# # Macaron layer kernel: gate broadcasts deferred into the next expert step, second half-batch normalisation moved into the stage and its routing moved later, and the recurrence split into increment and scan passes

A Trainium2 kernel in raw Bass, reviewed for correctness before it was run.

## The reference

~~~python
import numpy as np
import jax
import jax.numpy as jnp
def _softmax(x, axis=-1):
    return jax.nn.softmax(x, axis=axis)
def _gelu(x):
    return jax.nn.gelu(x, approximate=True)
def _silu(x):
    return jax.nn.silu(x)
def _sigmoid(x):
    return jax.nn.sigmoid(x)
def _layernorm(x, axis=-1, eps=1e-05):
    m = jnp.mean(x, axis=axis, keepdims=True)
    v = jnp.var(x, axis=axis, keepdims=True)
    return (x - m) / jnp.sqrt(v + eps)
def _scatter_add(tgt, idx, src, axis=0):
    return tgt.at[idx].add(src)
def _segment_sum(src, seg, n):
    return jax.ops.segment_sum(src, seg, n)
kernel_name = 'mk_macaron_d1_jaxref_r8_d4d0e9'
def setup_inputs(seed: int=0):
    np.random.seed(seed)
    _w = jnp.asarray
    def _L0_attn_setup():
        import jax, jax.numpy as jnp
        import numpy as np
        EPS = 1e-05
        key = jax.random.key(seed)
        ks = jax.random.split(key, 16)
        B, T, D = (8, 256, 128)
        Hh, KD, VD, LR, GLR = (4, 64, 128, 32, 64)
        s = 0.02
        w = lambda k, shape: jax.random.normal(k, shape, jnp.float32) * s
        return {'hidden_states': jax.random.normal(ks[0], (B, T, D), jnp.float32), 'mu_x': w(ks[1], (D,)), 'W_x1': w(ks[2], (5 * LR, D)), 'W_x2': w(ks[3], (D, 5 * LR)), 'x_bias': jnp.zeros((5, D), jnp.float32), 'W_r': w(ks[4], (KD, D)), 'W_k': w(ks[5], (KD, D)), 'W_v': w(ks[6], (VD, D)), 'W_g': w(ks[7], (VD, D)), 'A_w': w(ks[8], (GLR, D)), 'B_w': w(ks[9], (KD, GLR)), 'b_w': jnp.zeros((KD,), jnp.float32), 'bonus': w(ks[10], (Hh, KD // Hh)), 'gn_weight': jnp.ones((VD,), jnp.float32), 'gn_bias': jnp.zeros((VD,), jnp.float32), 'W_o': w(ks[11], (D, VD))}
    _L0_attn_in = _L0_attn_setup()
    def _L0_ffn_setup():
        import jax, jax.numpy as jnp
        import numpy as np
        B, N, C, F, E, K = (2, 256, 128, 512, 8, 2)
        key = jax.random.key(seed)
        k = jax.random.split(key, 6)
        xavier1 = float(np.sqrt(6.0 / (C + F)))
        xavier2 = float(np.sqrt(6.0 / (F + C)))
        return {'x': jax.random.normal(k[0], (B, N, C), dtype=jnp.float32), 'router_w': jax.random.normal(k[1], (E, C), dtype=jnp.float32) * 0.01, 'w1': jax.random.uniform(k[2], (E, F, C), dtype=jnp.float32, minval=-xavier1, maxval=xavier1), 'b1': jnp.zeros((E, F), dtype=jnp.float32), 'w2': jax.random.uniform(k[3], (E, C, F), dtype=jnp.float32, minval=-xavier2, maxval=xavier2), 'b2': jnp.zeros((E, C), dtype=jnp.float32)}
    _L0_ffn_in = _L0_ffn_setup()
    _d = {'L0_attn_hidden_states': _L0_attn_in['hidden_states'], 'L0_attn_mu_x': _L0_attn_in['mu_x'], 'L0_attn_W_x1': _L0_attn_in['W_x1'], 'L0_attn_W_x2': _L0_attn_in['W_x2'], 'L0_attn_x_bias': _L0_attn_in['x_bias'], 'L0_attn_W_r': _L0_attn_in['W_r'], 'L0_attn_W_k': _L0_attn_in['W_k'], 'L0_attn_W_v': _L0_attn_in['W_v'], 'L0_attn_W_g': _L0_attn_in['W_g'], 'L0_attn_A_w': _L0_attn_in['A_w'], 'L0_attn_B_w': _L0_attn_in['B_w'], 'L0_attn_b_w': _L0_attn_in['b_w'], 'L0_attn_bonus': _L0_attn_in['bonus'], 'L0_attn_gn_weight': _L0_attn_in['gn_weight'], 'L0_attn_gn_bias': _L0_attn_in['gn_bias'], 'L0_attn_W_o': _L0_attn_in['W_o'], 'L0_ffn_router_w': _L0_ffn_in['router_w'], 'L0_ffn_w1': _L0_ffn_in['w1'], 'L0_ffn_b1': _L0_ffn_in['b1'], 'L0_ffn_w2': _L0_ffn_in['w2'], 'L0_ffn_b2': _L0_ffn_in['b2']}
    _x0 = _d['L0_attn_hidden_states']
    _d['L0_attn_hidden_states'] = jax.random.normal(jax.random.fold_in(jax.random.key(seed), 1), (2, 1024, 128), dtype=_x0.dtype)
    del _x0
    return _d
def reference(L0_attn_hidden_states, L0_attn_mu_x, L0_attn_W_x1, L0_attn_W_x2, L0_attn_x_bias, L0_attn_W_r, L0_attn_W_k, L0_attn_W_v, L0_attn_W_g, L0_attn_A_w, L0_attn_B_w, L0_attn_b_w, L0_attn_bonus, L0_attn_gn_weight, L0_attn_gn_bias, L0_attn_W_o, L0_ffn_router_w, L0_ffn_w1, L0_ffn_b1, L0_ffn_w2, L0_ffn_b2):
    def _L0_attn_ref(hidden_states, mu_x, W_x1, W_x2, x_bias, W_r, W_k, W_v, W_g, A_w, B_w, b_w, bonus, gn_weight, gn_bias, W_o):
        import jax, jax.numpy as jnp
        import numpy as np
        EPS = 1e-05
        B, T, D = hidden_states.shape
        Hh = bonus.shape[0]
        x = hidden_states
        shifted = jnp.pad(x, ((0, 0), (1, 0), (0, 0)))[:, :T]
        delta = shifted - x
        lr = W_x1.shape[0] // 5
        z = jnp.tanh((x + delta * mu_x) @ W_x1.T).reshape(B, T, 5, lr)
        mus = jnp.einsum('blnr,dnr->blnd', z, W_x2.reshape(D, 5, lr)) + x_bias
        r_mu, w_mu, k_mu, v_mu, g_mu = (mus[:, :, i] for i in range(5))
        r = (x + delta * r_mu) @ W_r.T
        w = jnp.tanh((x + delta * w_mu) @ A_w.T) @ B_w.T + b_w
        k = (x + delta * k_mu) @ W_k.T
        v = (x + delta * v_mu) @ W_v.T
        g = (x + delta * g_mu) @ W_g.T
        K = W_r.shape[0] // Hh
        V = W_v.shape[0] // Hh
        r = r.reshape(B, T, Hh, K)
        k = k.reshape(B, T, Hh, K)
        w = -jnp.exp(w.reshape(B, T, Hh, K))
        v = v.reshape(B, T, Hh, V)
        u = bonus
        def step(S, inp):
            q_t, k_t, v_t, w_t = inp
            kv = k_t[..., :, None] * v_t[..., None, :]
            o_t = jnp.einsum('bhk,bhkv->bhv', q_t, S + u[None, :, :, None] * kv)
            S = jnp.exp(w_t)[..., None] * S + kv
            return (S, o_t)
        S0 = jnp.zeros((B, Hh, K, V), dtype=x.dtype)
        xs = (jnp.swapaxes(r, 0, 1), jnp.swapaxes(k, 0, 1), jnp.swapaxes(v, 0, 1), jnp.swapaxes(w, 0, 1))
        _, o = jax.lax.scan(step, S0, xs)
        o = jnp.swapaxes(o, 0, 1)
        mean = o.mean(-1, keepdims=True)
        var = o.var(-1, keepdims=True)
        o = (o - mean) / jnp.sqrt(var + EPS)
        o = o.reshape(B, T, Hh * V) * gn_weight + gn_bias
        o = o * jax.nn.silu(g)
        return o @ W_o.T
    def _L0_ffn_ref(x, router_w, w1, b1, w2, b2):
        import jax, jax.numpy as jnp
        import numpy as np
        B, N, C, F, E, K = (2, 256, 128, 512, 8, 2)
        Bb, Nn, Cc = x.shape
        x_flat = x.reshape(-1, Cc)
        logits = jnp.einsum('tc,ec->te', x_flat, router_w)
        probs = jax.nn.softmax(logits, axis=-1)
        top_w, top_idx = jax.lax.top_k(probs, K)
        top_w = top_w / (jnp.sum(top_w, axis=-1, keepdims=True) + 1e-09)
        h = jnp.einsum('tc,efc->tef', x_flat, w1) + b1[None]
        h = jax.nn.relu(h)
        y = jnp.einsum('tef,ecf->tec', h, w2) + b2[None]
        sel = jnp.take_along_axis(y, top_idx[:, :, None], axis=1)
        out = jnp.einsum('tkc,tk->tc', sel, top_w)
        return out.reshape(Bb, Nn, Cc)
    x = L0_attn_hidden_states
    x = x + 0.5 * _L0_ffn_ref(_layernorm(x, axis=-1), L0_ffn_router_w, L0_ffn_w1, L0_ffn_b1, L0_ffn_w2, L0_ffn_b2)
    x = x + _L0_attn_ref(_layernorm(x, axis=-1), L0_attn_mu_x, L0_attn_W_x1, L0_attn_W_x2, L0_attn_x_bias, L0_attn_W_r, L0_attn_W_k, L0_attn_W_v, L0_attn_W_g, L0_attn_A_w, L0_attn_B_w, L0_attn_b_w, L0_attn_bonus, L0_attn_gn_weight, L0_attn_gn_bias, L0_attn_W_o)
    x = x + 0.5 * _L0_ffn_ref(_layernorm(x, axis=-1), L0_ffn_router_w, L0_ffn_w1, L0_ffn_b1, L0_ffn_w2, L0_ffn_b2)
    return x
_drawn_inputs = setup_inputs
def setup_inputs(seed=0):
    import zlib
    import numpy as np
    out = dict(_drawn_inputs(seed))
    spreads = {'L0_attn_x_bias': (0.0, 0.379),
     'L0_attn_b_w': (0.0, 0.8),
     'L0_attn_gn_weight': (1.0, 0.6),
     'L0_attn_gn_bias': (0.0, 0.8),
     'L0_ffn_b1': (0.0, 0.1),
     'L0_ffn_b2': (0.0, 0.1)}
    factors = {'L0_attn_mu_x': 8.0,
     'L0_attn_W_x1': 8.0,
     'L0_attn_W_x2': 8.0,
     'L0_attn_A_w': 8.0,
     'L0_attn_B_w': 8.0,
     'L0_attn_bonus': 8.0}
    for name, (base, spread) in spreads.items():
        noise = np.random.default_rng([zlib.crc32(name.encode()), seed]).standard_normal(out[name].shape)
        drawn = base * np.exp(spread * noise) if base else spread * noise
        out[name] = jnp.asarray(drawn.astype(out[name].dtype))
    for name, factor in factors.items():
        out[name] = (out[name] * factor).astype(out[name].dtype)
    return out
~~~

## The kernel before

This version passed the check below.

Parts that the change does not touch are left out, as marked.

~~~python
from contextlib import ExitStack
import concourse.bass as bass
from concourse import mybir
ALU = mybir.AluOpType
ACT = mybir.ActivationFunctionType
AX = mybir.AxisListType
F32 = mybir.dt.float32
F32R = mybir.dt.float32r
P = 128
NB = 2
NT = 512
E, FC = 8, 4
STEPS = NB * E
KD, NH, NV = 16, 4, 32
NG, VG = 2, 16
BH = NB * NH
EPS = 1e-5
STAGES = [(0, None), (1, 0), (0, 1), (1, None)]
LN_FFN = [0, 2, 6, 10]
LN_ATT = [4, 8]
MIX = [(1, 0), (0, 0), (2, 0), (1, 1), (0, 1), (2, 1), (3, 0), (4, 0), (4, 1), (3, 1)]
MIX_AT = {0: (0, 3), 2: (3, 6), 3: (6, 9), 5: (9, 10)}
T_AN, T_Z, T_MUS, T_PR, T_SC, T_PO = 3, 11, 14, 20, 28, 51
SN, SD = 3, 2
H32, HS, QS, SS = 4, 6, 8, 4
C_ID, C_RED, C_CEN, C_AVG, C_BET, C_TIE = 0, 128, 256, 512, 640, 768
C_SEL = C_TIE + 64
C_ALL = C_SEL + VG * P
W_X1, W_X2, W_X2B, W_R, W_K, W_A, W_B = 0, 160, 288, 416, 480, 544, 608
W_V = 672
W_G = W_V + NG * NB * P
W_O = W_G + NG * NB * P
W_RT = W_O + NG * NB * P
W_B1, W_B2 = W_RT + E, W_RT + E + E * FC
W_MU, W_XB = W_B2 + E, W_B2 + E + 1
W_BW, W_U, W_GW, W_GB = W_XB + 5, W_XB + 6, W_XB + 7, W_XB + 7 + NG
W_ALL = W_GB + NG
def program(nc, xT_in, wexp_in, small_in, const_in, out):
    with ExitStack() as ctx:
        def sb(name, shape, dt=F32):
            return ctx.enter_context(nc.sbuf_tensor(name, shape, dt))
        def sem(name):
            return ctx.enter_context(nc.semaphore(name))
# ... lines 44 to 50 left out
        S = pool_a[:, 4 * NT:4 * NT + SS * (NT + 1)].rearrange("p (a n) -> p a n", a=SS)
        whi = sb("whi", [P, E, 2, FC, P], F32R)
        wlo = sb("wlo", [P, E, 2, FC, P], F32R)
        small = sb("small", [P, W_ALL])
        const = sb("const", [P, C_SEL])
# ... lines 56 to 72 left out
        G = sb("G", [P, 2, NT])
# ... lines 74 to 85 left out
        sg = sb("sg", [P, NG, NT])
        carry = sb("carry", [P, NV])
        U = [ctx.enter_context(nc.psum_tensor(f"U{i}", [P, NT], F32)) for i in range(3)]
        Y = [ctx.enter_context(nc.psum_tensor(f"Y{i}", [P, NT], F32)) for i in range(2)]
        R = [ctx.enter_context(nc.psum_tensor(f"R{i}", [P, NT], F32)) for i in range(2)]
        OB = ctx.enter_context(nc.psum_tensor("OB", [P, NT], F32))
        A = R + [OB]
        ident = const[:, C_ID:C_ID + P]
        tie = const[:, C_TIE:C_TIE + 64].rearrange("p (t e) -> p t e", e=E)
        def w(at, n, rows=slice(0, P)):
            return small[rows, at:at + n]
        x_in, w_in, small_l, const_l, sel_l = sem("x_in"), [sem("w_in0"), sem("w_in1")], sem("small_in"), sem("const_in"), sem("sel_in")
        whi_s, wlo_s, sel_r, rw_r, setup, out_done = sem("w_hi"), sem("w_lo"), sem("sel_r"), sem("rw_r"), sem("setup"), sem("out_done")
        ln_src, ln_var, ln_std, ln_nrm, ln_T = (sem(n) for n in ("ln_src", "ln_var", "ln_std", "ln_nrm", "ln_T"))
        xn_hi, xn_lo, xa_rdy = sem("xn_hi"), sem("xn_lo"), sem("xa_rdy")
        lg, lg_sub, p_exp, gates = sem("logits"), sem("logits_sub"), sem("p_exp"), sem("gates")
        up, h_f, h_lo, down = sem("up"), sem("h_f"), sem("h_lo"), sem("down")
        g_T, g_c, comb, acc = sem("g_T"), sem("g_c"), sem("comb"), sem("acc")
        dch, pch = sem("dve_chain"), sem("carry_r")
        xa_zero, xa_prev, xm_r, z_p, z_r, mus, mterm, u_r = (sem(n) for n in ("xa_zero", "xa_prev", "xm_r", "z_p", "z_r", "mus", "mterm", "u_r"))
# ... lines 106 to 112 left out
        def _(sp):
# ... lines 114 to 122 left out
                    sp.dma_start(small[:, :], small_in).then_inc(small_l, 16)
            sp.dma_start(sel_raw, const_in[:, C_SEL:C_ALL]).then_inc(sel_l, 16)
            sp.wait_ge(x_in, 16)
            sp.dma_start(xT[:, 1, :, :], xi[:, 1]).then_inc(x_in, 16)
            ov = out.rearrange("p (h b n) -> p h b n", h=2, b=NB)
            for s in (2, 3):
                for b in range(NB):
                    sp.wait_ge(acc, s * STEPS + (b + 1) * E)
                    sp.dma_start(ov[:, s - 2, b], xT[:, s - 2, b, :]).then_inc(out_done, 16)
            sp.wait_ge(out_done, 64)
        @block.tensor
        def _(pe):
            mm = pe.matmul
            def ffn_up(s, i, f):
                b, e = divmod(i, E)
                g = s * STEPS + i
                n = g * FC + f
                item = 5 * g + f
                if item >= 3:
                    wait_u(item - 3)
                if f == 0 and i % E == 0:
                    pe.wait_ge(xn_hi, 2 * s + b + 1)
                    pe.wait_ge(xn_lo, 2 * s + b + 1)
                if s == 0 and f == 0 and b == 0:
                    pe.wait_ge(whi_s, e + 1)
                    pe.wait_ge(wlo_s, e + 1)
                dst = U[item % 3][:, :]
                mm(dst, wlo[:, e, 0, f, :], xhi[:, b, :], start=True, stop=False)
                mm(dst, whi[:, e, 0, f, :], xlo[:, b, :], start=False, stop=False)
                mm(dst, whi[:, e, 0, f, :], xhi[:, b, :], start=False, stop=True).then_inc(up, 1)
            def wait_u(item):
                g, f = divmod(item, 5)
                if f < FC:
                    pe.wait_ge(h_f, g * FC + f + 1)
                else:
                    pe.wait_ge(g_c, g + 1)
            def ffn_down(g, f):
                e, n = g % E, g * FC + f
                if f == 0 and g >= 2:
                    pe.wait_ge(comb, g - 1)
                pe.wait_ge(h_lo, n + 1)
                dst = Y[g % 2][:, :]
                mm(dst, wlo[:, e, 1, f, :], hhi[:, n % HS, :], start=(f == 0), stop=False)
                mm(dst, whi[:, e, 1, f, :], hlo[:, n % HS, :], start=False, stop=False)
                mm(dst, whi[:, e, 1, f, :], hhi[:, n % HS, :], start=False, stop=(f == FC - 1)).then_inc(down, 1)
            def gates_out(s, i):
                b, e = divmod(i, E)
                item = 5 * (s * STEPS + i) + FC
                wait_u(item - 3)
                pe.wait_ge(gates, 2 * s + b + 1)
                for t in range(4):
                    last = pe.transpose(U[item % 3][:, t * P:(t + 1) * P], gate[:, 4 * b + t, e:e + 1].to_broadcast([P, P]), ident)
                last.then_inc(g_T, 1)
            def to_tokens(bank, half, b):
                for t in range(4):
                    last = pe.transpose(A[bank][:, t * P:(t + 1) * P], xT[:, half, b, t * P:(t + 1) * P], ident)
                last.then_inc(ln_src, 1)
            def to_channels(k, bank):
                pe.wait_ge(ln_nrm, k + 1)
                for t in range(4):
                    last = pe.transpose(A[bank][:, t * P:(t + 1) * P], xnt[:, k % 2 * 4 + t, :], ident)
                last.then_inc(ln_T, 1)
            def prep_src(s, b):
                if s == 1:
                    pe.wait_ge(x_in, 32)
                    pe.wait_ge(xn_lo, b + 1)
                if s >= 2:
                    pe.wait_ge(yo_r, NG * (s - 1))
                    pe.wait_ge(x_att, NB * (s - 1) if b else NB * (s - 2) + 1)
                to_tokens(1 - b, STAGES[s][0], b)
            def logits(s, b):
# ... lines 194 to 197 left out
                if 2 * s + b > 0:
                    pe.wait_ge(lg_sub, 2 * s + b)
                if s >= 2:
                    pe.wait_ge(x_att, NB * (s - 2) + 1)
                for t in range(4):
                    dst = A[2][:, (4 * b + t) * E:(4 * b + t + 1) * E]
                    for n, (x, r) in enumerate(((xlo, 1), (xlo, 0), (xhi, 1), (xhi, 0))):
                        last = mm(dst, x[:, b, t * P:(t + 1) * P], rwh[:, r, :], start=(n == 0), stop=(n == 3))
                last.then_inc(lg, 1)
            def z_of(h, n):
                if n < NB:
                    if n == 0:
                        pe.wait_ge(xm_r, h + 1)
                    else:
                        pe.wait_ge(xa_rdy, 2 * h + 1)
                    mm(A[1 + n][:, :], w(W_X1, P), xm[:, n, :], start=True, stop=True).then_inc(z_p, 1)
                else:
                    pe.wait_ge(xa_rdy, 2 * h + 2)
                    for b in range(NB):
                        last = mm(A[0][32 * b:32 * b + 32, :], w(W_X1 + P, 32), xm[:, b, :], start=True, stop=True)
                    last.then_inc(z_p, 1)
            def mus_of(h, n):
                i, b = MIX[n]
                if n < 3:
                    pe.wait_ge(z_r, 3 * h + 3)
                else:
                    pe.wait_ge(mterm, 10 * h + n - 2)
                if i < 4:
                    mm(A[(n + 1) % 3][:, :], w(W_X2, P, slice(32 * i, 32 * i + 32)), z0[32 * i:32 * i + 32, b, :],
                       start=True, stop=True).then_inc(mus, 1)
                else:
                    mm(A[(n + 1) % 3][:, :], w(W_X2B, P, slice(32 * b, 32 * b + 32)), z1[32 * b:32 * b + 32, :],
                       start=True, stop=True).then_inc(mus, 1)
# ... lines 231 to 238 left out
            def v_spread(h, m):
                g, j = order(m)
                if m >= 2:
                    pe.wait_ge(kv_r, h * NV + m - 1)
                else:
                    pe.wait_ge(sg_r, NG * h + (2 if m == 0 else 1))
                    pe.wait_ge(sel_r, 1)
                    pe.wait_ge(vlo_r, NG * (h + 1))
                mm(A[m % 2][:, :], sel[:, j, :], vlo[:, g, :], start=True, stop=False)
                mm(A[m % 2][:, :], sel[:, j, :], vhi[:, g, :], start=False, stop=True).then_inc(vb, 1)
            def reduce(h, n):
                pe.wait_ge(qs_r, h * NV + 4 * n + 4)
                if n == 0:
                    pe.wait_ge(e_r, h + 1)
# ... lines 253 to 259 left out
            def centre(h):
                pe.wait_ge(o_r, NG * (h + 1))
                for g in range(NG):
                    for g2 in range(NG):
                        c0 = C_CEN if g == g2 else C_CEN + P
                        last = mm(A[g][:, :], const[:, c0:c0 + P], o[:, g2, :], start=(g2 == 0), stop=(g2 == 1))
                    last.then_inc(cen, 1)
# ... lines 267 to 270 left out
                        last = mm(A[2][:, t * BH:(t + 1) * BH], xm[:, g, t * P:(t + 1) * P], const[:, C_AVG:C_AVG + BH],
                                  start=(g == 0), stop=(g == 1))
                last.then_inc(var_p, 1)
            def deviation_out(h):
                pe.wait_ge(rsd_r, h + 1)
                for t in range(4):
                    last = pe.transpose(A[2][:, t * P:(t + 1) * P], quk[:, t * P:(t + 1) * P], ident)
                last.then_inc(rsd_p, 1)
            def out_proj(h):
                pe.wait_ge(yo_r, NG * (h + 1))
                for b in range(NB):
                    for g in range(NG):
                        last = mm(A[2 * (1 - b)][:, :], w(W_O + (g * NB + b) * P, P), o[:, g, :], start=(g == 0), stop=(g == 1))
                    last.then_inc(yp, 1)
            def beside(s, h, t):
                if t == 0 and s > 0:
                    logits(s, 0)
                if t == 1 and s > 0:
                    logits(s, 1)
                if s == 0:
                    if t == 40:
                        prep_src(1, 0)
                    if t == 44:
                        to_channels(LN_FFN[1], 1)
                    if t == 52:
                        prep_src(1, 1)
                    if t == 56:
                        to_channels(LN_FFN[1] + 1, 0)
                if h is None:
                    return
                k = LN_ATT[h]
                if t == T_AN:
                    for b in range(NB):
                        pe.wait_ge(acc, h * STEPS + (b + 1) * E)
                        pe.wait_ge(xn_lo, 2 * s + 2)
                        to_tokens(b, h, b)
                if t == T_AN + 6:
                    pe.wait_ge(gates, 2 * s + 2)
                    to_channels(k, 2)
                    to_channels(k + 1, 0)
                if t == T_Z:
                    z_of(h, 0)
                    z_of(h, 1)
                if t == T_Z + 1:
                    z_of(h, 2)
                if t - T_MUS in MIX_AT:
                    for n in range(*MIX_AT[t - T_MUS]):
                        mus_of(h, n)
                if t == T_PR:
                    pe.wait_ge(mterm, 10 * h + 8)
                    pe.wait_ge(u_r, 10 * h + 4)
                    proj_bk(h, 2, W_A, 1)
                    pe.wait_ge(mterm, 10 * h + 9)
                    pe.wait_ge(u_r, 10 * h + 5)
                    proj_bk(h, 0, W_R, 0)
# ... lines 326 to 341 left out
                if t == T_PR + 6:
# ... lines 343 to 348 left out
                    proj_vbh(h, 0, W_G, 4, 1)
                for m in scanned(t):
                    v_spread(h, m)
                for m in scanned(t - 2):
                    if m % 4 == 3:
                        reduce(h, m // 4)
# ... lines 355 to 363 left out
                    for b in range(NB):
                        prep_src(s + 1, b)
            pe.wait_ge(const_l, 16)
            pe.wait_ge(x_in, 16)
            for b in range(NB):
                prep_src(0, b)
            for b in range(NB):
                to_channels(b, 1 - b)
            for b in range(NB):
                logits(0, b)
            for s, (half, h) in enumerate(STAGES):
                for i in range(STEPS):
                    g = s * STEPS + i
                    for f in range(FC):
                        ffn_up(s, i, f)
                        for c in downs(s, i, f):
                            ffn_down(g - 1, c)
                        beside(s, h, 4 * i + f)
                    gates_out(s, i)
                if h is not None:
                    for b in range(NB):
                        to_channels(LN_FFN[s + 1] + b, 1 - b)
            for f in range(FC):
                ffn_down(4 * STEPS - 1, f)
        @block.scalar
        def _(act):
            def split_w(e):
                act.wait_ge(w_in[e % 2], 16 * (e // 2 + 1))
                act.activation(whi[:, e].rearrange("p a f n -> p (a f n)"), wraw[:, e % 2, :], ACT.Copy).then_inc(whi_s, 1)
            def deviation(k):
                act.wait_ge(ln_var, k + 1)
                v = slice(k % 2 * 4, k % 2 * 4 + 4)
                act.activation(std[:, v], mv[:, v, 1], ACT.Sqrt, bias=epsc[:, 0:1]).then_inc(ln_std, 1)
            def ffn_hi(s, b):
                act.wait_ge(ln_T, LN_FFN[s] + b + 1)
                if s >= 1:
                    act.wait_ge(up, ((s - 1) * STEPS + (b + 1) * E) * FC)
                act.activation(xhi[:, b, :], A[1 - b][:, :], ACT.Copy).then_inc(xn_hi, 1)
            def experts_exp(s, b):
                act.wait_ge(lg_sub, 2 * s + b + 1)
                act.activation(rt[:, 1, 0:4].rearrange("p t e -> p (t e)"), rt[:, 0, 0:4].rearrange("p t e -> p (t e)"),
                               ACT.Exp).then_inc(p_exp, 1)
            def relu(s, i, f):
                g = s * STEPS + i
                n = g * FC + f
                act.wait_ge(up, n + 1)
                if n >= H32:
                    act.wait_ge(h_lo, n - H32 + 1)
                if n >= HS:
                    act.wait_ge(down, n - HS + 1)
                bias = w(W_B1 + i % E * FC + f, 1)
                src = U[(5 * g + f) % 3][:, :]
                act.activation(h32[:, n % H32, :], src, ACT.Relu, bias=bias)
                act.activation(hhi[:, n % HS, :], src, ACT.Relu, bias=bias).then_inc(h_f, 1)
            def gate_copy(s, i):
                g = s * STEPS + i
                act.wait_ge(g_T, g + 1)
                if g >= 2:
                    act.wait_ge(comb, g - 1)
                act.activation(G[:, g % 2, :], U[(5 * g + FC) % 3][:, :], ACT.Copy).then_inc(g_c, 1)
            def beside(s, h, t):
                if s > 0 and t == 1:
                    experts_exp(s, 0)
                if s > 0 and t == 2:
                    experts_exp(s, 1)
                if s == 0:
                    if t == 41:
                        deviation(LN_FFN[1])
                    if t == 45:
                        ffn_hi(1, 0)
                    if t == 53:
                        deviation(LN_FFN[1] + 1)
                    if t == 63:
                        ffn_hi(1, 1)
                if h is None:
                    return
                k = LN_ATT[h]
                if t == T_AN + 2:
                    deviation(k)
                    deviation(k + 1)
                if t == T_AN + 6:
                    for b in range(NB):
                        act.wait_ge(ln_T, k + b + 1)
                        if h == 1 and b == 0:
                            act.wait_ge(xa_prev, 1)
                        act.activation(xa[:, b, 1:NT + 1], A[(2, 0)[b]][:, :], ACT.Copy).then_inc(xa_rdy, 1)
                if t == T_Z + 1:
                    for b in range(NB):
                        act.wait_ge(z_p, 3 * h + b + 1)
                        act.activation(z0[:, b, :], A[1 + b][:, :], ACT.Tanh).then_inc(z_r, 1)
                if t == T_Z + 2:
                    act.wait_ge(z_p, 3 * h + 3)
                    act.activation(z1, A[0][0:64, :], ACT.Tanh).then_inc(z_r, 1)
                if t == T_PR + 1:
                    act.wait_ge(pr, 7 * h + 1)
                    act.activation(aw, A[2][:, :], ACT.Tanh).then_inc(aw_r, 1)
                    act.wait_ge(pr, 7 * h + 2)
                    act.activation(q[:, :], A[0][:, :], ACT.Copy).then_inc(q_r, 1)
                    act.wait_ge(pr, 7 * h + 3)
                    act.activation(kk[:, :], A[1][:, :], ACT.Copy).then_inc(k_r, 1)
                if T_PR + 4 <= t < T_PR + 6:
                    g = t - T_PR - 4
                    if g == 0:
                        act.wait_ge(bet, h + 1)
                        act.activation(quk, A[1][:, :], ACT.Copy).then_inc(bet_c, 1)
                    act.wait_ge(pr, 7 * h + 4 + g)
                    act.activation(vhi[:, g, :], A[2 - 2 * g][:, :], ACT.Copy).then_inc(vhi_r, 1)
                if t == T_PR + 6:
                    act.wait_ge(pr, 7 * h + 6)
# ... lines 473 to 487 left out
                if t == T_PO + 4:
                    act.wait_ge(rsd_p, h + 1)
                    act.activation(aw, A[2][:, :], ACT.Copy).then_inc(rsd_b, 1)
                if t == T_PO + 10:
                    for b in range(NB):
                        deviation(LN_FFN[s + 1] + b)
            act.wait_ge(setup, 1)
            deviation(0)
            deviation(1)
            split_w(0)
            ffn_hi(0, 0)
            split_w(1)
            ffn_hi(0, 1)
            experts_exp(0, 0)
            experts_exp(0, 1)
            act.wait_ge(small_l, 16)
            for s, (half, h) in enumerate(STAGES):
                for i in range(STEPS):
                    for f in range(FC):
                        relu(s, i, f)
                        beside(s, h, 4 * i + f)
                    gate_copy(s, i)
                    if s == 0 and i + 2 < E:
                        split_w(i + 2)
                if h is not None:
                    for b in range(NB):
                        ffn_hi(s + 1, b)
        @block.vector
        def _(dve):
            count = [0]
            def link(ins):
                count[0] += 1
                ins.then_inc(dch, 1)
                dve.wait_ge(dch, count[0])
            def split_w(e):
                dve.wait_ge(w_in[e % 2], 16 * (e // 2 + 1))
                dve.wait_ge(whi_s, e + 1)
                dve.tensor_tensor(wlo[:, e].rearrange("p a f n -> p (a f n)"), wraw[:, e % 2, :],
                                  whi[:, e].rearrange("p a f n -> p (a f n)"), ALU.subtract).then_inc(wlo_s, 1)
            def stats(k, bank):
                dve.wait_ge(ln_src, k + 1)
                t0 = k % 2 * 4
                for t in range(4):
                    last = dve.bn_stats(bst[:, t0 + t, :], A[bank][:, t * P:(t + 1) * P])
# ... lines 532 to 535 left out
            def normalise(k, bank):
# ... lines 537 to 542 left out
                last.then_inc(ln_nrm, 1)
            def ffn_lo(s, b):
                dve.wait_ge(xn_hi, 2 * s + b + 1)
                dve.tensor_tensor(xlo[:, b, :], A[1 - b][:, :], xhi[:, b, :], ALU.subtract).then_inc(xn_lo, 1)
            def bc(x):
                return x.rearrange("p (t a) -> p t a", a=1).to_broadcast([P, 4, E])
            def flat(x):
                return x.rearrange("p t e -> p (t e)")
            def route_a(s, b):
                dve.wait_ge(lg, 2 * s + b + 1)
                L = A[2][:, 4 * b * E:4 * (b + 1) * E].rearrange("p (t e) -> p t e", e=E)
                link(dve.tensor_reduce(rs[:, 0, 0:4], L, AX.X, ALU.max))
                dve.tensor_tensor(rt[:, 0, 0:4], L, bc(rs[:, 0, 0:4]), ALU.subtract).then_inc(lg_sub, 1)
            def route_b(s, b):
                def r(n):
                    return rs[:, n, 0:4]
                def m(n):
                    return rt[:, n, 0:4]
                tie4 = tie[:, 0:4]
                dve.wait_ge(p_exp, 2 * s + b + 1)
# ... lines 563 to 578 left out
                link(dve.tensor_tensor(m(3), m(7), m(2), ALU.mult))
                link(dve.scalar_tensor_tensor(out=r(6), in0=r(3), scalar=1e-9, in1=r(4), op0=ALU.add, op1=ALU.add))
                link(dve.reciprocal(r(7), r(6)))
                link(dve.tensor_scalar(r(5), r(7), 0.5, None, ALU.mult))
                if s >= 1:
                    dve.wait_ge(g_T, (s - 1) * STEPS + (b + 1) * E)
                dve.tensor_tensor(gate[:, 4 * b:4 * b + 4, :], m(3), bc(r(5)), ALU.mult).then_inc(gates, 1)
            def split_h(n):
                dve.wait_ge(h_f, n + 1)
                dve.tensor_tensor(hlo[:, n % HS, :], h32[:, n % H32, :], hhi[:, n % HS, :], ALU.subtract).then_inc(h_lo, 1)
            def combine(g):
                dve.wait_ge(down, (g + 1) * FC)
                dve.wait_ge(g_c, g + 1)
                if g >= 2:
                    dve.wait_ge(acc, g - 1)
                dve.scalar_tensor_tensor(out=gy[:, g % 2, :], in0=Y[g % 2][:, :], scalar=w(W_B2 + g % E, 1),
                                         in1=G[:, g % 2, :], op0=ALU.add, op1=ALU.mult).then_inc(comb, 1)
            def scan(h, m):
                n = h * NV + m
                dve.wait_ge(vb, n + 1)
                dve.tensor_tensor(kv[:, n % 2, :], A[m % 2][:, :], kk[:, :], ALU.mult).then_inc(kv_r, 1)
                if n >= SS:
                    dve.wait_ge(qs_r, n - SS + 1)
                if m == 0:
                    dve.wait_ge(dec_r, h + 1)
                    if h == 1:
                        dve.wait_ge(pch, NV)
                dve.wait_ge(kv_r, n + 1)
                dve.tensor_tensor_scan(S[:, n % SS, 1:NT + 1], dec[:, :], kv[:, n % 2, :], carry[:, m:m + 1] if h else 0.0,
                                       ALU.mult, ALU.add).then_inc(st_r, 1)
            def take_o(h, g):
                dve.wait_ge(red, h * 8 + 4 * g + 4)
                dve.tensor_tensor(o[:, g, :], A[2][:, :], o[:, g, :], ALU.add).then_inc(o_r, 1)
            def group_norm(h, part):
                for g in range(NG):
                    if part == 0:
                        if g == 0:
                            dve.wait_ge(rsd_b, h + 1)
                        ins = dve.tensor_tensor(z0[:, g, :], A[g][:, :], aw, ALU.mult)
                    if part == 1:
                        ins = dve.tensor_scalar(z0[:, g, :], z0[:, g, :], w(W_GW + g, 1), w(W_GB + g, 1), ALU.mult, ALU.add)
                    if part == 2:
                        dve.scalar_tensor_tensor(out=o[:, g, :], in0=z0[:, g, :], scalar=0.5, in1=sg[:, g, :],
                                                 op0=ALU.mult, op1=ALU.mult).then_inc(yo_r, 1)
                if part < 2:
                    link(ins)
            def beside(s, h, t):
                if s > 0 and t == 0:
                    route_a(s, 0)
                if s > 0 and t == 1:
                    route_a2(s)
                if s > 0 and t == 2:
                    route_b(s, 1)
                if s == 0:
                    if t == 40:
                        stats(LN_FFN[1], 1)
                    if t == 42:
                        normalise(LN_FFN[1], 1)
                    if t == 46:
                        ffn_lo(1, 0)
                    if t == 52:
                        stats(LN_FFN[1] + 1, 0)
                    if t == 54:
                        normalise(LN_FFN[1] + 1, 0)
                    if t == 32:
                        dve.wait_ge(sel_l, 16)
                        dve.tensor_copy(sel[:, :, :].rearrange("p j n -> p (j n)"), sel_raw).then_inc(sel_r, 1)
                if h is None:
                    return
                k = LN_ATT[h]
                if t == T_AN:
# ... lines 650 to 673 left out
                    for g in range(NG):
                        dve.wait_ge(vhi_r, NG * h + g + 1)
                        dve.tensor_tensor(vlo[:, g, :], A[2 - 2 * g][:, :], vhi[:, g, :], ALU.subtract).then_inc(vlo_r, 1)
                    dve.wait_ge(bet_c, h + 1)
                    for g in range(NG):
                        dve.tensor_tensor(o[:, g, :], A[2 - 2 * g][:, :], quk, ALU.mult).then_inc(bv_r, 1)
                if t == T_PR + 6:
                    dve.wait_ge(sg_t, NG * h + 1)
                    dve.scalar_tensor_tensor(out=sg[:, 0, :], in0=sg[:, 0, :], scalar=1.0, in1=A[1][:, :],
                                             op0=ALU.add, op1=ALU.mult).then_inc(sg_r, 1)
                if t == T_PR + 7:
                    dve.wait_ge(sg_t, NG * h + 2)
                    dve.scalar_tensor_tensor(out=sg[:, 1, :], in0=sg[:, 1, :], scalar=1.0, in1=A[0][:, :],
                                             op0=ALU.add, op1=ALU.mult).then_inc(sg_r, 1)
                    if h == 0:
                        dve.memset(S[:, :, 0:1], 0.0).then_inc(s_zero, 1)
                for m in scanned(t):
                    scan(h, m)
                for m in scanned(t - 2):
                    if m % VG == VG - 1:
                        take_o(h, m // VG)
                if t == T_PO + 3:
                    dve.wait_ge(sd_r, h + 1)
                    link(dve.reciprocal(rsd, sd))
                    dve.tensor_copy(quk.rearrange("p (t a e) -> p t a e", t=4, a=VG),
                                    rsd.rearrange("p (t a e) -> p t a e", t=4, a=1).to_broadcast([P, 4, VG, BH])).then_inc(rsd_r, 1)
                if T_PO + 4 <= t < T_PO + 7:
                    group_norm(h, t - T_PO - 4)
                if t == T_PO + 8:
                    for b in range(NB):
                        dve.wait_ge(yp, NB * h + b + 1)
                        dve.tensor_tensor(xT[:, h, b, :], A[2 * (1 - b)][:, :], xT[:, h, b, :], ALU.add).then_inc(x_att, 1)
                if T_PO + 9 <= t < T_PO + 11:
                    stats(LN_FFN[s + 1] + t - T_PO - 9, T_PO + 10 - t)
                if T_PO + 11 <= t < T_PO + 13:
                    normalise(LN_FFN[s + 1] + t - T_PO - 11, T_PO + 12 - t)
            def route_a2(s):
                route_b(s, 0)
                route_a(s, 1)
            dve.memset(epsc[:, :], EPS).then_inc(setup, 1)
            for b in range(NB):
                stats(b, 1 - b)
            for b in range(NB):
                normalise(b, 1 - b)
            dve.wait_ge(small_l, 16)
            link(dve.tensor_copy(rwh[:, 0, :], w(W_RT, E)))
            dve.tensor_tensor(rwh[:, 1, :], w(W_RT, E), rwh[:, 0, :], ALU.subtract).then_inc(rw_r, 1)
            ffn_lo(0, 0)
            split_w(0)
            ffn_lo(0, 1)
            for b in range(NB):
                route_a(0, b)
                route_b(0, b)
            split_w(1)
            for s, (half, h) in enumerate(STAGES):
                for i in range(STEPS):
                    g = s * STEPS + i
                    for f in range(FC):
                        split_h(g * FC + f)
                        if FC - 1 in downs(s, i, f):
                            combine(g - 1)
                        beside(s, h, 4 * i + f)
                    if s == 0 and i + 2 < E:
                        split_w(i + 2)
                if s == 0:
                    ffn_lo(1, 1)
                if h is not None:
                    for b in range(NB):
                        ffn_lo(s + 1, b)
            combine(4 * STEPS - 1)
        @block.gpsimd
        def _(pool):
            def add_y(g):
                s, i = divmod(g, STEPS)
                pool.wait_ge(comb, g + 1)
                if g >= 1:
                    pool.wait_ge(acc, g)
                dst = xT[:, STAGES[s][0], i // E, :]
                pool.tensor_tensor(dst, dst, gy[:, g % 2, :], ALU.add).then_inc(acc, 1)
            def read_state(h, m):
                n = h * NV + m
                pool.wait_ge(st_r, n + 1)
                if n >= QS:
                    pool.wait_ge(red, (n - QS) // 4 + 1)
                if h == 0:
                    pool.tensor_copy(carry[:, m:m + 1], S[:, n % SS, NT:NT + 1]).then_inc(pch, 1)
                else:
                    pool.wait_ge(seed, m + 1)
                pool.tensor_tensor(qs[:, n % QS, :], q[:, :], S[:, n % SS, 0:NT], ALU.mult).then_inc(qs_r, 1)
            def seed_state(m):
                n = NV + m
                pool.wait_ge(pch, m + 1)
                pool.wait_ge(qs_r, n - SS + 1)
                pool.tensor_copy(S[:, n % SS, 0:1], carry[:, m:m + 1]).then_inc(seed, 1)
            def beside(s, h, t):
                if h is None:
                    return
                if T_MUS <= t < T_MUS + 5:
                    for n in (2 * (t - T_MUS), 2 * (t - T_MUS) + 1):
                        i, b = MIX[n]
                        pool.wait_ge(mterm, 10 * h + n + 1)
                        pool.tensor_tensor(u[:, i, b, :], u[:, i, b, :], xa[:, b, 1:NT + 1], ALU.add).then_inc(u_r, 1)
                        if h == 0 and n == 9:
                            pool.wait_ge(u_r, 10)
                            pool.tensor_copy(xa[:, :, 0:1], xa[:, :, NT:NT + 1]).then_inc(xa_prev, 1)
                if t == T_SC:
                    if h == 0:
                        pool.wait_ge(s_zero, 1)
                    else:
                        pool.wait_ge(pr, 14)
                        for m in range(2):
                            seed_state(m)
                if T_SC <= t:
                    for m in scanned(t):
                        read_state(h, m)
                        if h == 1 and m + 2 < NV:
                            seed_state(m + 2)
            for s, (half, h) in enumerate(STAGES):
                for i in range(STEPS):
                    g = s * STEPS + i
                    for f in range(FC):
                        if FC - 1 in downs(s, i, f):
                            add_y(g - 1)
                        beside(s, h, 4 * i + f)
            add_y(4 * STEPS - 1)
def scanned(t):
    def up_to(n):
        return min(max(n * SN // SD, 0), NV)
    return range(up_to(t - T_SC), up_to(t - T_SC + 1))
def downs(s, i, f):
    if i > 0:
        return [f]
    if s == 0:
        return []
    return [[0, 1], [2, 3], [], []][f]
def order(m):
    g, r = divmod(m, VG)
    n, c = divmod(r, 4)
    return g, 4 * c + n
def lay_out(d):
    import numpy as np
    f = np.float32
    x = np.asarray(d["L0_attn_hidden_states"])
    xT = np.ascontiguousarray(x.reshape(NB, 2, NT, P).transpose(3, 1, 0, 2).reshape(P, 2 * NB * NT))
    w1, w2 = np.asarray(d["L0_ffn_w1"]), np.asarray(d["L0_ffn_w2"])
    wexp = np.zeros((P, E, 2, FC, P), f)
    wexp[:, :, 0] = w1.reshape(E, FC, P, P).transpose(3, 0, 1, 2)
    wexp[:, :, 1] = w2.reshape(E, P, FC, P).transpose(3, 0, 2, 1)
    s = np.zeros((P, W_ALL), f)
    g = {k[8:]: np.asarray(v) for k, v in d.items() if k.startswith("L0_attn_")}
# ... lines 824 to 831 left out
    for at, name in ((W_V, "W_v"), (W_G, "W_g")):
        v = s[:, at:at + NG * NB * P].reshape(P, NG, NB, VG, NB, NH)
        src = g[name].reshape(NH, NG, VG, P).transpose(3, 1, 2, 0)
        for b in range(NB):
            v[:, :, b, :, b, :] = src
        s[:, at:at + NG * NB * P] = v.reshape(P, -1)
    v = np.zeros((VG, NB, NH, NG, NB, P), f)
    src = g["W_o"].reshape(P, NH, NG, VG).transpose(3, 1, 2, 0)
    for b in range(NB):
        v[:, b, :, :, b, :] = src
    s[:, W_O:W_O + NG * NB * P] = v.reshape(P, -1)
    s[:, W_RT:W_RT + E] = np.asarray(d["L0_ffn_router_w"]).T
    s[:, W_B1:W_B1 + E * FC] = np.asarray(d["L0_ffn_b1"]).reshape(E * FC, P).T
    s[:, W_B2:W_B2 + E] = np.asarray(d["L0_ffn_b2"]).T
    s[:, W_MU] = g["mu_x"]
    s[:, W_XB:W_XB + 5] = g["x_bias"].T
    s[:, W_BW] = np.tile(g["b_w"], NB)
    s[:, W_U] = np.tile(g["bonus"].reshape(-1), NB)
    for at, name in ((W_GW, "gn_weight"), (W_GB, "gn_bias")):
        src = g[name].reshape(NH, NG, VG).transpose(2, 0, 1)
        s[:, at:at + NG] = np.broadcast_to(src[:, None], (VG, NB, NH, NG)).reshape(P, NG)
    c = np.zeros((P, C_ALL), f)
    eye = np.eye(P, dtype=f)
# ... lines 855 to 859 left out
    for n in range(4):
        cols = np.arange(32)
        c[:, C_RED + 32 * n:C_RED + 32 * n + 32] = (cols[None, :] // BH == n) & (cols[None, :] % BH == bh_k[:, None])
    same = (bh_v[:, None] == bh_v[None, :]).astype(f) / NV
    c[:, C_CEN:C_CEN + P] = eye - same
    c[:, C_CEN + P:C_CEN + 2 * P] = -same
    c[:, C_AVG:C_AVG + P] = same
    c[:, C_BET:C_BET + P] = bh_k[:, None] == bh_v[None, :]
    c[:, C_TIE:C_TIE + 64] = np.tile(E - np.arange(E), 8)[None, :]
    return {"xT_dram": xT, "wexp_dram": wexp.reshape(P, -1), "small_dram": s, "const_dram": c}
def kernel(**inputs):
    import numpy as np
# ... lines 872 to 875 left out
    args = [nc.dram_tensor(n, a.shape, F32, kind="ExternalInput").ap() for n, a in arrays.items()]
    out = nc.dram_tensor("out_dram", (P, 2 * NB * NT), F32, kind="ExternalOutput").ap()
    program(nc, *args, out)
    r = run(nc, [arrays], core_ids=[0])
    y = r.results[0]["out_dram"].reshape(P, 2, NB, NT)
    return np.ascontiguousarray(y.transpose(2, 1, 3, 0).reshape(NB, 2 * NT, P))
~~~

## The change

The change removes stalls at expert and stage boundaries. Each expert's gate broadcast moves from the end of its step to after the second up-projection of the next step, and the three-bank `U` ring is renumbered to match. For stages 2 and 3 the second batch's channel transpose and hi/lo split are done in the first trip of the stage instead of being finished before it starts, and its routing, already inside the stage, is spread over later trips. In the recurrence, all `kv` increments of a trip are issued before its scans, so that one increment's completion latency is covered by the next increment.

~~~diff
--- before.py
+++ after.py
@@ -136,27 +136,27 @@
             def ffn_up(s, i, f):
                 b, e = divmod(i, E)
                 g = s * STEPS + i
                 n = g * FC + f
-                item = 5 * g + f
-                if item >= 3:
-                    wait_u(item - 3)
+                free_u(item_of(g, f))
                 if f == 0 and i % E == 0:
                     pe.wait_ge(xn_hi, 2 * s + b + 1)
                     pe.wait_ge(xn_lo, 2 * s + b + 1)
                 if s == 0 and f == 0 and b == 0:
                     pe.wait_ge(whi_s, e + 1)
                     pe.wait_ge(wlo_s, e + 1)
-                dst = U[item % 3][:, :]
+                dst = U[item_of(g, f) % 3][:, :]
                 mm(dst, wlo[:, e, 0, f, :], xhi[:, b, :], start=True, stop=False)
                 mm(dst, whi[:, e, 0, f, :], xlo[:, b, :], start=False, stop=False)
                 mm(dst, whi[:, e, 0, f, :], xhi[:, b, :], start=False, stop=True).then_inc(up, 1)
-            def wait_u(item):
-                g, f = divmod(item, 5)
-                if f < FC:
-                    pe.wait_ge(h_f, g * FC + f + 1)
+            def free_u(item):
+                g, n = divmod(item - 3, 5)
+                if item < 3 or g == 0 and n == 2:
+                    return
+                if n == 2:
+                    pe.wait_ge(g_c, g)
                 else:
-                    pe.wait_ge(g_c, g + 1)
+                    pe.wait_ge(h_f, g * FC + (n if n > 2 else n + 1))
             def ffn_down(g, f):
                 e, n = g % E, g * FC + f
                 if f == 0 and g >= 2:
                     pe.wait_ge(comb, g - 1)
@@ -164,12 +164,13 @@
                 dst = Y[g % 2][:, :]
                 mm(dst, wlo[:, e, 1, f, :], hhi[:, n % HS, :], start=(f == 0), stop=False)
                 mm(dst, whi[:, e, 1, f, :], hlo[:, n % HS, :], start=False, stop=False)
                 mm(dst, whi[:, e, 1, f, :], hhi[:, n % HS, :], start=False, stop=(f == FC - 1)).then_inc(down, 1)
-            def gates_out(s, i):
+            def gates_out(g):
+                s, i = divmod(g, STEPS)
                 b, e = divmod(i, E)
-                item = 5 * (s * STEPS + i) + FC
-                wait_u(item - 3)
+                item = gate_item(g)
+                free_u(item)
                 pe.wait_ge(gates, 2 * s + b + 1)
                 for t in range(4):
                     last = pe.transpose(U[item % 3][:, t * P:(t + 1) * P], gate[:, 4 * b + t, e:e + 1].to_broadcast([P, P]), ident)
                 last.then_inc(g_T, 1)
@@ -284,9 +285,11 @@
                     last.then_inc(yp, 1)
             def beside(s, h, t):
                 if t == 0 and s > 0:
                     logits(s, 0)
-                if t == 1 and s > 0:
+                    if s > 1:
+                        to_channels(LN_FFN[s] + 1, 0)
+                if t == 2 and s > 0:
                     logits(s, 1)
                 if s == 0:
                     if t == 40:
                         prep_src(1, 0)
@@ -304,9 +307,9 @@
                         pe.wait_ge(acc, h * STEPS + (b + 1) * E)
                         pe.wait_ge(xn_lo, 2 * s + 2)
                         to_tokens(b, h, b)
                 if t == T_AN + 6:
-                    pe.wait_ge(gates, 2 * s + 2)
+                    pe.wait_ge(lg_sub, 2 * s + 2)
                     to_channels(k, 2)
                     to_channels(k + 1, 0)
                 if t == T_Z:
                     z_of(h, 0)
@@ -377,13 +380,14 @@
                     for f in range(FC):
                         ffn_up(s, i, f)
                         for c in downs(s, i, f):
                             ffn_down(g - 1, c)
+                        if g > 0 and f == 1:
+                            gates_out(g - 1)
                         beside(s, h, 4 * i + f)
-                    gates_out(s, i)
                 if h is not None:
-                    for b in range(NB):
-                        to_channels(LN_FFN[s + 1] + b, 1 - b)
+                    to_channels(LN_FFN[s + 1], 1)
+            gates_out(4 * STEPS - 1)
             for f in range(FC):
                 ffn_down(4 * STEPS - 1, f)
         @block.scalar
         def _(act):
@@ -411,21 +415,22 @@
                     act.wait_ge(h_lo, n - H32 + 1)
                 if n >= HS:
                     act.wait_ge(down, n - HS + 1)
                 bias = w(W_B1 + i % E * FC + f, 1)
-                src = U[(5 * g + f) % 3][:, :]
+                src = U[item_of(g, f) % 3][:, :]
                 act.activation(h32[:, n % H32, :], src, ACT.Relu, bias=bias)
                 act.activation(hhi[:, n % HS, :], src, ACT.Relu, bias=bias).then_inc(h_f, 1)
-            def gate_copy(s, i):
-                g = s * STEPS + i
+            def gate_copy(g):
                 act.wait_ge(g_T, g + 1)
                 if g >= 2:
                     act.wait_ge(comb, g - 1)
-                act.activation(G[:, g % 2, :], U[(5 * g + FC) % 3][:, :], ACT.Copy).then_inc(g_c, 1)
+                act.activation(G[:, g % 2, :], U[gate_item(g) % 3][:, :], ACT.Copy).then_inc(g_c, 1)
             def beside(s, h, t):
+                if s > 1 and t == 0:
+                    ffn_hi(s, 1)
                 if s > 0 and t == 1:
                     experts_exp(s, 0)
-                if s > 0 and t == 2:
+                if s > 0 and t == 3:
                     experts_exp(s, 1)
                 if s == 0:
                     if t == 41:
                         deviation(LN_FFN[1])
@@ -504,15 +509,16 @@
             for s, (half, h) in enumerate(STAGES):
                 for i in range(STEPS):
                     for f in range(FC):
                         relu(s, i, f)
+                        if f == 1 and (s, i) != (0, 0):
+                            gate_copy(s * STEPS + i - 1)
                         beside(s, h, 4 * i + f)
-                    gate_copy(s, i)
                     if s == 0 and i + 2 < E:
                         split_w(i + 2)
                 if h is not None:
-                    for b in range(NB):
-                        ffn_hi(s + 1, b)
+                    ffn_hi(s + 1, 0)
+            gate_copy(4 * STEPS - 1)
         @block.vector
         def _(dve):
             count = [0]
             def link(ins):
@@ -592,12 +598,14 @@
                 if g >= 2:
                     dve.wait_ge(acc, g - 1)
                 dve.scalar_tensor_tensor(out=gy[:, g % 2, :], in0=Y[g % 2][:, :], scalar=w(W_B2 + g % E, 1),
                                          in1=G[:, g % 2, :], op0=ALU.add, op1=ALU.mult).then_inc(comb, 1)
-            def scan(h, m):
+            def increment(h, m):
                 n = h * NV + m
                 dve.wait_ge(vb, n + 1)
                 dve.tensor_tensor(kv[:, n % 2, :], A[m % 2][:, :], kk[:, :], ALU.mult).then_inc(kv_r, 1)
+            def scan(h, m):
+                n = h * NV + m
                 if n >= SS:
                     dve.wait_ge(qs_r, n - SS + 1)
                 if m == 0:
                     dve.wait_ge(dec_r, h + 1)
@@ -624,11 +632,15 @@
                     link(ins)
             def beside(s, h, t):
                 if s > 0 and t == 0:
                     route_a(s, 0)
+                    if s > 1:
+                        ffn_lo(s, 1)
                 if s > 0 and t == 1:
-                    route_a2(s)
+                    route_b(s, 0)
                 if s > 0 and t == 2:
+                    route_a(s, 1)
+                if s > 0 and t == T_Z:
                     route_b(s, 1)
                 if s == 0:
                     if t == 40:
                         stats(LN_FFN[1], 1)
@@ -687,8 +699,10 @@
                                              op0=ALU.add, op1=ALU.mult).then_inc(sg_r, 1)
                     if h == 0:
                         dve.memset(S[:, :, 0:1], 0.0).then_inc(s_zero, 1)
                 for m in scanned(t):
+                    increment(h, m)
+                for m in scanned(t):
                     scan(h, m)
                 for m in scanned(t - 2):
                     if m % VG == VG - 1:
                         take_o(h, m // VG)
@@ -706,11 +720,8 @@
                 if T_PO + 9 <= t < T_PO + 11:
                     stats(LN_FFN[s + 1] + t - T_PO - 9, T_PO + 10 - t)
                 if T_PO + 11 <= t < T_PO + 13:
                     normalise(LN_FFN[s + 1] + t - T_PO - 11, T_PO + 12 - t)
-            def route_a2(s):
-                route_b(s, 0)
-                route_a(s, 1)
             dve.memset(epsc[:, :], EPS).then_inc(setup, 1)
             for b in range(NB):
                 stats(b, 1 - b)
             for b in range(NB):
@@ -737,10 +748,9 @@
                         split_w(i + 2)
                 if s == 0:
                     ffn_lo(1, 1)
                 if h is not None:
-                    for b in range(NB):
-                        ffn_lo(s + 1, b)
+                    ffn_lo(s + 1, 0)
             combine(4 * STEPS - 1)
         @block.gpsimd
         def _(pool):
             def add_y(g):
@@ -795,8 +805,12 @@
                         if FC - 1 in downs(s, i, f):
                             add_y(g - 1)
                         beside(s, h, 4 * i + f)
             add_y(4 * STEPS - 1)
+def item_of(g, f):
+    return 5 * g + f + (f >= 2)
+def gate_item(g):
+    return 5 * (g + 1) + 2
 def scanned(t):
     def up_to(n):
         return min(max(n * SN // SD, 0), NV)
     return range(up_to(t - T_SC), up_to(t - T_SC + 1))
~~~

## The check

The check is the build for the chip, then a run in the instruction-level simulator with its race detector on. The run must end, and the outputs must be finite and agree with the reference within bounds. The ways it can end:

A. it passes
B. a data race: two accesses to the same memory (SBUF, PSUM or DRAM) that nothing orders, a PSUM bank conflict among them
C. a semaphore race: a wait that different increments can meet, or an increment or clear that is not ordered with a wait and can change what the wait sees
D. deadlock or hang: instructions wait on each other for ever, whether the build finds the cycle, the simulator stops, or the run times out
E. NaN or inf turns up in an output or on the way
F. wrong values: finite, but they differ from the reference by more than the check allows
G. a read of memory that was never written or still holds another tile's data, or an access out of bounds
H. the build refuses the kernel: no space, an operand or instruction that the hardware rules do not allow, or a check of the builder such as low-precision accumulation
I. the chip stops the program with an error

## The review, before the run

**U ring.** `item_of` gives 5g, 5g+1, 5g+3, 5g+4, and `gate_item(g-1)` is 5g+2.
- `free_u(5g)` looks at 5(g-1)+2 and waits `g_c >= g-1`, which is gate g-2. This is right.
- 5g+1 waits `h_f >= 4(g-1)+3`; 5g+2 waits `h_f >= 4g`; 5g+3 and 5g+4 wait 4g+1 and 4g+2. All name the bank's last reader.
- Item 2 never exists, and `g == 0 and n == 2` skips it.
- The tail gate is item 322. It waits `h_f >= 256`, the reader of item 319, which is in the same bank.
- ACT reads banks through the same functions. Safe.

**Gates.** `gates_out(g-1)` follows the down-projections at f=1. `gate_copy(g-1)` follows the second relu, and `combine(g-1)` comes at f=3, or at f=1 on a stage's first step. `G` is guarded by `comb >= g-1`. `route_b(s,1)` waits `g_T >= 16s`, which PE reaches at t=1, well before t=11. The first batch-1 gate of a stage is needed at t=37. No cycle.

**Late second batch.** PE runs `to_channels` 6 | 7, 8, 9, 10 | 11, so `ln_T` stays in order. `ffn_hi(s,1)` waits `ln_T >= LN_FFN[s]+2` and every `up` of the previous stage. `ffn_lo(s,1)` waits `xn_hi >= 2s+2`. Bank `A[0]` is rewritten at t=3 only after `xn_lo >= 2s+2`. `logits(s,0)` precedes the transpose; if its omitted waits are per batch, as the initial calls suggest, nothing is circular.

**Routing scratch.** `route_b(s,0)` waits `p_exp` before `route_a(s,1)` overwrites `rt[:,0]`. `experts_exp(s,1)` waits `lg_sub >= 2s+2`, which follows `route_b(s,0)`. Replacing `gates` by `lg_sub` before `to_channels(k, 2)` is enough, because within the routing only `route_a` reads `A[2]`. `rt` and `rs` now live until t=11. An overlay with attention buffers in the omitted declarations would matter, but none is visible.

**Recurrence: least trusted.** `kv` is still indexed by `n % 2`, and the diff does not touch its allocation. `scanned` yields m=0 at t=28, then 1,2 at 29, 3 at 30, and 4,5 at 31.
- The old DVE order was inc0 scan0 inc1 scan1 inc2. The wait `kv_r >= n+1` in scan1 proved inc1 complete, and scan0 before it, so inc2 could reuse slot 0.
- The new order is scan0, inc1, inc2, scan1, scan2, inc3. inc2 writes slot 0, which scan0 reads.
- The only wait in inc2 is `vb >= 3`. `v_spread(2)` waits `kv_r >= 1`, which proves inc0 and not scan0.
- `split_h` in between waits `h_f`, whose chain reaches only older DVE work.
- inc3 against scan1 on slot 1 is the same: the wait in scan2 proves inc2, which precedes scan1, and `vb >= 4` proves only inc1.
- inc4 against scan2 is still covered, through scan3 waiting on inc3. inc5 against scan3 is not.

These are write-after-read pairs on one engine, so DVE queue order alone separates them. The Trainium skill's VectorE page reports stale same-engine reads after writes, which is a different direction, and such an overwrite would probably be harmless on silicon.

The kernel itself treats queue order as insufficient elsewhere. `seed_state` makes Pool wait on its own `qs_r` before overwriting a column Pool has read. In the old order, a second `kv` slot would have no purpose on an in-order engine if that order were enough. A detector that demands a semaphore edge reports inc2 against scan0. One that accepts in-order reads lets the kernel pass.

**Counts.** Each touched semaphore has one incrementing engine, and the waits are monotone. `v_spread(m)` needs inc(m-2) only, so issuing two increments first cannot deadlock.

**Numerics.** The arithmetic is unchanged. No shape or dtype changes.

Chances: A 38, B 50, C 1, D 4, E 1, F 3, G 1, H 2, I 0.
Forecast: B

## The result

The version failed with a data race.

~~~text
RaceCondition: Single-core race (core 0)
WRITE(pool_a) without proper synchronization with prior op READ(pool_a) which is DVE instruction #320, but this WRITE is only synchronized with DVE instructions through #319.
Prior Instruction I-5604 : DVE TensorScalarPtr wait:S[kv_r]>=1 out=[dt.float32@pool_a_set+2049:[[5120, 128], [1, 512]]] in=[dt.float32@dec_set:[[512, 128], [1, 512]], 0, dt.float32@pool_a_set:[[5120, 128], [1, 512]]] op0=AluOpType.mult reverse0=False op1=AluOpType.add reverse1=False apply_transpose=False is_tensor_scalar_addr=False is_scalar_tensor_tensor=True is_tensor_tensor_scan=True negate_second_output=False  update:S[st_r]++1
Current Instruction I-5610 : DVE TensorTensor wait:S[vb]>=3 out=[dt.float32@pool_a_set:[[5120, 128], [1, 512]]] in=[dt.float32@R0_set:[[512, 128], [1, 512]], dt.float32@kk_set:[[512, 128], [1, 512]]] op=AluOpType.mult  update:S[kv_r]++1
~~~

## The repair

A later version passed the same check. Against the failing version:

~~~diff
--- before.py
+++ after.py
@@ -596,18 +596,20 @@
                 dve.wait_ge(down, (g + 1) * FC)
                 dve.wait_ge(g_c, g + 1)
                 if g >= 2:
                     dve.wait_ge(acc, g - 1)
                 dve.scalar_tensor_tensor(out=gy[:, g % 2, :], in0=Y[g % 2][:, :], scalar=w(W_B2 + g % E, 1),
                                          in1=G[:, g % 2, :], op0=ALU.add, op1=ALU.mult).then_inc(comb, 1)
             def increment(h, m):
                 n = h * NV + m
                 dve.wait_ge(vb, n + 1)
+                if n >= 2:
+                    dve.wait_ge(st_r, n - 1)
                 dve.tensor_tensor(kv[:, n % 2, :], A[m % 2][:, :], kk[:, :], ALU.mult).then_inc(kv_r, 1)
             def scan(h, m):
                 n = h * NV + m
                 if n >= SS:
                     dve.wait_ge(qs_r, n - SS + 1)
                 if m == 0:
                     dve.wait_ge(dec_r, h + 1)
                     if h == 1:
                         dve.wait_ge(pch, NV)
~~~

## Why

**The fault.** The change splits the old `scan` into `increment` and `scan` and issues all increments of a trip before its scans:

`for m in scanned(t): increment(h, m)` and then `for m in scanned(t): scan(h, m)`

The buffer between them did not change. `increment` writes `kv[:, n % 2, :]`, and `scan` reads the same slot. Increment n therefore overwrites what scan n-2 reads, and something must order the two.

**The trips.** With `T_SC = 28`, `SN, SD = 3, 2`, `scanned` gives m=0 at t=28, m=1 and 2 at t=29, m=3 at t=30, m=4 and 5 at t=31. On VectorE, for these buffers:

- before: inc0 scan0 inc1 scan1 inc2 scan2
- after: inc0 scan0 | inc1 inc2 scan1 scan2 | inc3 scan3

**What used to order it.** scan1 waits `kv_r >= 2`, which inc1 raises. inc1 stands after scan0 in the queue, so by inc2 the engine had waited on something later than scan0. No line states this protection of slot 0; it came from the wait that scan1 needs for its own input.

**What is left.** inc2 now runs before scan1. Its own wait is `vb >= 3`. That is raised by `v_spread` for m=2, which waits `kv_r >= 1`, and only inc0 is needed for that. inc1 waits `vb >= 2`, which says nothing of scan0. The `split_h` between them waits `h_f`, and the VectorE work behind that is older than scan0. So the ordering stops just before scan0.

**The message.** The prior instruction is the scan with `wait:S[kv_r]>=1`, which is n=0. It reads `pool_a` at offset 0 and writes at 2049, which is slot 0 of `S`, column 1, since `S` starts at 4·512 = 2048. The current instruction is the multiply with `wait:S[vb]>=3`, which is n=2. It reads `R0` and writes `pool_a` at offset 0, so that offset is `kv` slot 0. The read is #320 and the write is synchronised only through #319. inc0 directly precedes scan0 in the code, which fits #319 being inc0.

**Further pairs.** By the same count, inc3 against scan1 and inc5 against scan3 lack an edge. inc4 against scan2 is covered, because scan3 waits for inc3. The message names one pair, so the others are counts from the code.

**The repair.** It adds two lines to `increment`:

`if n >= 2:` and `dve.wait_ge(st_r, n - 1)`

Each scan raises `st_r` by one, in order, so `st_r >= n - 1` means that scans 0 to n-2 are complete. Scan n-2 is the last reader of slot n % 2. For n=2 the wait is `st_r >= 1`, which is scan0. The formula holds for every n, across both values of h. It cannot block: in a trip with two increments, the second needs a scan of the trip before, which is earlier in the queue.

This is a true ordering edge and not a way to hide the report. Nothing else differs between the failing and the passing version, so the `U` ring renumbering, the deferred gates and the moved routing and normalisation have no part in the fault.

**Not settled.** No run compares the values of the failing version with the reference, and no run shows how many further pairs the detector would have reported.

## On a chip

Nothing shown says that the chip would go wrong. The read and the overwrite are in one in-order VectorE queue with other VectorE work between them (`split_h` and inc1 for the reported pair). For two consecutive VectorE instructions, the Trainium skill's VectorE page reports stale results for a read after a write with no intervening op, and does not cover an overwrite after a read, so harm here is neither measured nor excluded.

## The review in hindsight

The review named the cause and chose the right letter. The deciding step was to write out both VectorE orders trip by trip and ask what each wait proves: "`v_spread(2)` waits `kv_r >= 1`, which proves inc0 and not scan0." The tool reported exactly that pair, with inc2's wait `vb >= 3` that the review had also named.

Its list of neighbours, inc3 against scan1 as uncovered and inc4 against scan2 as covered through scan3, also follows from the code.

What it left open was whether the detector accepts queue order for an overwrite after a read on one engine; hence 38 for a pass. The precedent it used there, `seed_state` waiting on Pool's own `qs_r`, is a guard of the same kind, against an overwrite after a read on one engine. It is on GpSimd, though, so it could not settle what the detector asks of VectorE. The run settled it: the detector does not accept VectorE's queue order for such a pair.

## What to carry to other kernels

When a loop of VectorE instructions that produces and consumes in turn is split into a pass of producers and a pass of consumers, recount every rotating buffer between them: producer n needs a wait or an explicit drain that proves consumer n minus the slot count complete. A consumer's wait for its own input may also have been what protected the reuse of the slot, and moving that wait later removes the protection without any visible deletion. The race detector here did not accept VectorE's queue order as ordering an overwrite after a read, so wait on the consumer's own completion semaphore.
